# Four cross-attention and feed-forward layers with expert routing and quantised weights

A Trainium2 kernel in raw Bass, and a series of changes to it. Each change is traced through the code, then its result is given.

The kernel keeps the activations `x` in SBUF and runs four layers, each a cross-attention over 77 context rows followed by a feed-forward block, with one instruction stream per engine. PE does matmuls and transposes into eight PSUM banks, split into the rings `S` (four banks), `TR` (two) and `O` (two); each key in `bank_keys` is given a bank and a use count, and `full` and `free` semaphores count fills and releases. In `attention`, for each of eight 128-row tiles, DVE subtracts the row maximum into `pr`, ACT takes the exponential, the pool scales by the reciprocal sums, PE transposes through `TR`, ACT copies to `prT`, and `weighted` multiplies by the values. The semaphores `p_exp`, `p_recip`, `p_ready` and `pT_used` order these steps across engines, and `step` makes DVE wait for its own instruction where a later one reads the result. SP loads weights by DMA and reuses buffers whose earlier readers have finished.

## The inputs

The reference program's inputs, by name, type and shape:

~~~text
x: float32 [2, 512, 128]
ctx_1024: float32 [2, 77, 128]
mask_Bx1xSxS2_if1: int32 [2, 1, 512, 77]
g_xattn: float32 [4]
g_ffn: float32 [4]
L0_xattn_w_sim: float32 [384]
L0_xattn_b_sim: float32 [1]
L0_xattn_W_qv: float32 [512, 128]
L0_xattn_b_qv: float32 [128]
L0_ffn_w1_shared: float32 [128, 512]
L0_ffn_w2_shared: float32 [512, 128]
L0_ffn_w1_routed: float32 [8, 128, 512]
L0_ffn_w2_routed: float32 [8, 512, 128]
L0_ffn_w_router: float32 [128, 8]
L1_xattn_Wq: float32 [128, 1024]
L1_xattn_Wk: float32 [128, 1024]
L1_xattn_Wv: float32 [128, 1024]
L1_xattn_Wo: float32 [1024, 128]
L1_ffn_w1: float32 [512, 128]
L1_ffn_b1: float32 [512]
L1_ffn_w2: float32 [128, 512]
L1_ffn_b2: float32 [128]
L2_xattn_Wq: float32 [128, 128]
L2_xattn_Wk: float32 [128, 128]
L2_xattn_Wv: float32 [128, 128]
L2_xattn_Wo: float32 [128, 128]
L2_xattn_bo: float32 [128]
L2_ffn_w_gate: float32 [512, 128]
L2_ffn_w_up: float32 [512, 128]
L2_ffn_w_down: float32 [128, 512]
L3_xattn_Wq: float32 [128, 128]
L3_xattn_bq: float32 [128]
L3_xattn_Wk: float32 [128, 128]
L3_xattn_bk: float32 [128]
L3_xattn_Wv: float32 [128, 128]
L3_xattn_bv: float32 [128]
L3_ffn_Wr: float32 [128, 8]
L3_ffn_br: float32 [8]
L3_ffn_W1: float32 [8, 128, 512]
L3_ffn_b1: float32 [8, 512]
L3_ffn_W2: float32 [8, 512, 128]
L3_ffn_b2: float32 [8, 128]
~~~

## The kernel

This version passes the check below. Parts that the changes do not touch are left out, as marked.

~~~python
from contextlib import ExitStack
import numpy as np
import concourse.bass as bass
from concourse import mybir
ALU = mybir.AluOpType
ACT = mybir.ActivationFunctionType
F32 = mybir.dt.float32
BF16 = mybir.dt.bfloat16
I32 = mybir.dt.int32
U32 = mybir.dt.uint32
AX = mybir.AxisListType.X
RMAX = bass.bass_isa.ReduceOp.max
RADD = bass.bass_isa.ReduceOp.add
P = 128
B, SEQ, D = 2, 512, 128
TB = SEQ // P
T = B * TB
R = 77
E = 8
FF = 512
C = FF // P
H = 16
HR = H * R
CH = -(-HR // P)
HB = 512 // R
HEADS = [(h, min(h + HB, H)) for h in range(0, H, HB)]
DH1, DH2 = 64, D // H
NK1 = H * DH1 // P
HALVES = [(h0, h1) for half in (0, H // 2) for h0, h1 in ((half, half + HB), (half + HB, half + H // 2))]
TCH = [(c, min(c + 4, CH)) for c in range(0, CH, 4)]
EPS = 1e-5
MAGIC = 1.5 * 2.0 ** 23
MASKED = -(2.0 ** 100)
GUESS = 1593268703.0
QP = 127.0
LAYERS = ["L0x", "L0f", "L1x", "L1f", "L2x", "L2f", "L3x", "L3f"]
class Ring:
    def __init__(self, banks, full, free, keys):
        self.banks, self.full_sems, self.free_sems = banks, full, free
        self.use = {k: (i % len(banks), i // len(banks)) for i, k in enumerate(keys)}
        assert len(self.use) == len(keys)
    def bank(self, key):
        return self.banks[self.use[key][0]]
    def full(self, key):
        return self.full_sems[self.use[key][0]]
    def free(self, key):
        return self.free_sems[self.use[key][0]]
    def reused(self, key):
        return self.use[key][1] > 0
    def freed_before(self, key):
        return self.free(key), self.use[key][1]
    def filled(self, key):
        return self.full(key), self.use[key][1] + 1
    def freed(self, key):
        return self.free(key), self.use[key][1] + 1
def bank_keys():
    s = ["cb0"]
    s += [("kv1", w, i) for w in range(2) for i in range(3)]
    s += [("m1", b, i) for b in range(B) for i in range(len(HALVES))]
    s += [("n1T", b, i) for b in range(B) for i in range(len(HALVES))]
    s += ["kv2", "k3", "m3", "v3"]
    t = [("n1", b, i) for b in range(B) for i in range(len(TCH))]
    t += [("v2", b, i) for b in range(B) for i in range(len(TCH))]
    o = []
    t += [("lnT", "L0x", b) for b in range(B)]
    s += [("sim", b) for b in range(B)]
    s += [("hc", b) for b in range(B)]
    t += [("aT0", b) for b in range(B)]
    s += [("hq", b) for b in range(B)]
    o += [("L0x", b) for b in range(B)]
    t += [("lnT", "L0f", b) for b in range(B)]
    s += [("router", b) for b in range(B)]
    for b in range(B):
        for e in range(E + 1):
            s += [("h0", b, e, c) for c in range(C)]
            o.append(("y0", b, e))
    for layer in ("L1x", "L2x"):
        t += [("lnT", layer, b) for b in range(B)]
        if layer == "L2x":
            s += [("q2", b) for b in range(B)]
        s += [(layer, 0, i) for i in range(len(HEADS))]
        for n in range(T):
            if n + 1 < T:
                s += [(layer, n + 1, i) for i in range(len(HEADS))]
            t += [("pT", layer, n, i) for i in range(len(TCH))]
            if n % TB == 0:
                o.append((layer, n // TB))
            if n % TB == TB - 1 and layer == "L2x":
                o.append(("o2", n // TB))
        if layer == "L1x":
            t += [("xqT", "L1f", b) for b in range(B)]
            s += [("h1", b, c) for b in range(B) for c in range(C)]
            o += [("L1f", b) for b in range(B)]
    t += [("xqT", "L2f", b) for b in range(B)]
    s += [(w, n) for n in range(T) for w in ("gate", "up")]
    t += [("guT", n) for n in range(T)]
    o += [("L2f", b) for b in range(B)]
    t += [("lnT", "L3x", b) for b in range(B)]
    s += [("s3", b) for b in range(B)]
    t += [("aT3", b) for b in range(B)]
    o += [("L3x", b) for b in range(B)]
    t += [("lnT", "L3f", b) for b in range(B)]
    s += [("mean", b) for b in range(B)]
    s += [("pick", b) for b in range(B)]
    s += [("h3", b, c) for b in range(B) for c in range(C)]
    o += [("L3f", b) for b in range(B)]
    return s, t, o
def program(nc, a, out):
    ctx = ExitStack()
    with ctx:
        def sb(name, shape, dt=F32):
            return ctx.enter_context(nc.sbuf_tensor(name, shape, dt))
        def sem(name):
            return ctx.enter_context(nc.semaphore(name))
# ... lines 115 to 143 left out
        ones = sb("ones", [P, P])
        iota8 = sb("iota8", [P, E])
        headmask = sb("headmask", [P, H])
        inv_seq = sb("inv_seq", [P, 1])
        G = sb("G", [P, 8])
        m0 = sb("m0", [P, B, R])
        cb0 = sb("cb0_row", [1, B * R])
        m1 = sb("m1", [P, B, HR])
        n1 = sb("n1", [P, B, CH, D])
        nT = sb("nT", [P, HR])
        kv2T = sb("kv2T", [P, 2, B * R])
        k2blk = sb("k2blk", [P, B, H, R])
        v2 = sb("v2", [P, B, CH, D])
        k3T = sb("k3T", [P, B * R])
        m3 = sb("m3", [P, B * R])
        cb3 = sb("cb3_row", [1, B * R])
        v3 = sb("v3", [R, B, D])
        penalty = sb("penalty", [P, T, R], BF16)
        fw1q = sb("fw1q", [P, FF], BF16)
# ... lines 163 to 183 left out
        logits = sb("logits", [P, B, TB, E])
        top = sb("top", [P, B, TB, 8])
        topi = sb("topi", [P, B, TB, 8], U32)
        topf = sb("topf", [P, B, TB, 8])
        tw = sb("tw", [P, B, 4, TB])
        cw = sb("cw", [P, B, TB, E])
        cw2 = sb("cw2", [P, B, TB, E])
        hT = sb("hT", [P, 2, C, TB * P])
        acc = sb("acc", [P, B, TB, D])
        pr = sb("pr", [P, 2, HR])
        prT = sb("prT", [P, 2, CH, P])
        pmax = sb("pmax", [P, 2, H])
        psums = sb("psums", [P, 2, 2, H])
        xqb = sb("xqb", [P, T, D], BF16)
        xqT = sb("xqT", [P, T * P], BF16)
        hmax = sb("hmax", [P, B * C + 2])
        hall = sb("hall", [P, 2])
        tsc = sb("tsc", [P, 8, T])
        gub = sb("gub", [P, 2, FF], BF16)
        mean3 = sb("mean3", [P, B])
        sc3 = sb("sc3", [1, B, 8])
        top3 = sb("top3", [1, B, 8])
# ... lines 206 to 214 left out
        b2s = wb0[0:1, :, :]
        mask = att[:, :, :, :].rearrange("p b t r -> p (b t) r").bitcast(I32)
        q2T = hqT
        o2T = hqT
        w1s = prodT
        w2s = acc[:, :, :, :].rearrange("p b t d -> p b (t d)")
        ctxTf = ctxT[:, :, :].rearrange("p b r -> p (b r)")
        ex_flat = experts[:, :, :, :].rearrange("p e w n -> p (e w n)")
        b1_flat = b1_3[:, :, :].rearrange("p e c -> p (e c)")
        b2_flat = nT[0:1, 0:E * D]
        def flat(w):
            return w[:, :, :].rearrange("p c k -> p (c k)")
        banks = [ctx.enter_context(nc.psum_tensor(f"bank{i}", [P, 512], F32)) for i in range(8)]
        s_keys, t_keys, o_keys = bank_keys()
        def ring(name, part, keys):
            return Ring(part, [sem(f"{name}{i}_full") for i in range(len(part))],
                        [sem(f"{name}{i}_free") for i in range(len(part))], keys)
        S = ring("S", banks[0:4], s_keys)
        TR = ring("T", banks[4:6], t_keys)
        O = ring("O", banks[6:8], o_keys)
        DMAS = {"x0": 1, "x1": 1, "ctx": 4, "gates": 2, "l0x": 3, "l1x": 4, "l2x": 2, "l3x": 3, "mask": 1,
                "l1f": 4, "l2f": 2, "l3f": 6, **{f"expert{k}": 2 for k in range(E + 1)}}
        ld_sem = {n: sem("loaded_" + n) for n in DMAS}
        def loaded(name):
            return ld_sem[name], 16 * DMAS[name]
# ... lines 240 to 275 left out
        def ln_done(layer, b):
            return ln_ready, 2 * LAYERS.index(layer) + b + 1
        def lnT_done(layer, b):
            return TR.freed(("lnT", layer, b))
        def pT_read(layer, n):
            if n % TB == TB - 1:
                return O.filled((layer, n // TB))
            g = T * (layer == "L2x") + n
            return pT_used, g + 1 - g // TB
        block = ctx.enter_context(nc.Block())
        @block.sync
        def _(sp):
            def ld(name, dst, src):
                sp.dma_start(dst, src).then_inc(ld_sem[name], 16)
            xr = a["x"].rearrange("b (t p) d -> p (b t) d", p=P)
            ld("x0", x[:, 0:TB, :], xr[:, 0:TB, :])
# ... lines 292 to 313 left out
            ld("l1f", fw2[:, :, :], a["fw2"])
            ld("l1f", fb1[:, :], a["fb1"])
            ld("l1f", b2_1[:, :], a["b2_1"].partition_broadcast(P))
            ld("l2f", fw_gu[:, :, :], a["fw_gu"])
            ld("l2f", fw_d[:, :, :], a["fw_d"])
            ld("l3f", wr3[:, :], a["wr3"])
            ld("l3f", br3[:, :], a["br3"])
            ld("l3f", b1_3[:, :, :], a["b1_3"])
            sp.wait_ge(*O.filled(("y0", B - 1, E)))
            ld("l3f", b2_flat, a["b2_3"])
            ld("l3f", experts[:, 0:E, 0, :], a["w1_3"])
            ld("l3f", experts[:, 0:E, 1, :], a["w2_3"])
            outr = out.rearrange("b (t p) d -> p (b t) d", p=P)
            for b in range(B):
                sp.wait_ge(x_final, b + 1)
                sp.dma_start(outr[:, b * TB:b * TB + TB, :], x[:, b * TB:b * TB + TB, :]).then_inc(stored, 16)
            sp.wait_ge(stored, 16 * B)
        @block.gpsimd
        def _(pool):
            pool.dma_start(gates[:, 0:4], a["g_xattn"].partition_broadcast(P)).then_inc(ld_sem["gates"], 16)
            pool.dma_start(gates[:, 4:8], a["g_ffn"].partition_broadcast(P)).then_inc(ld_sem["gates"], 16)
            pool.memset(ident[:, :], 0.0).then_inc(pool_step, 1)
            pool.memset(headmask[:, :], 1.0).then_inc(pool_step, 1)
            pool.memset(ones[:, :], 1.0)
            pool.memset(inv_seq[:, :], 1.0 / SEQ)
            pool.iota(iota8[:, :], pattern=[[1, E]], base=0, channel_multiplier=0,
                      allow_small_or_imprecise_dtypes=True).then_inc(const_ready, 1)
            pool.wait_ge(pool_step, 2)
            pool.affine_select(out=ident[:, :], in_=ident[:, :], compare_op=ALU.not_equal, fill=1.0,
                               base=0, pattern=[[-1, P]], channel_multiplier=1).then_inc(const_ready, 1)
            pool.affine_select(out=headmask[:, :], in_=headmask[:, :], compare_op=ALU.is_ge, fill=0.0,
                               base=0, pattern=[[-DH2, H]], channel_multiplier=1).then_inc(pool_step, 1)
            pool.wait_ge(pool_step, 3)
            pool.affine_select(out=headmask[:, :], in_=headmask[:, :], compare_op=ALU.is_ge, fill=0.0,
                               base=DH2 - 1, pattern=[[DH2, H]], channel_multiplier=-1).then_inc(const_ready, 1)
            pool.wait_ge(const_ready, 2)
            pool.tensor_copy(identb[:, :], ident[:, :]).then_inc(const_ready, 1)
            for b in range(B):
                pool.wait_ge(bmax_ready, b + 1)
                pool.partition_all_reduce(bat[:, b, 1:2], bat[:, b, 0:1], P, RMAX).then_inc(bmax_all, 1)
            pool.wait_ge(wstat_ready, 1)
            pool.partition_all_reduce(wall[:, 0:2], wstat[:, 0:2], P, RMAX)
            pool.partition_all_reduce(wall[:, 2:5], wstat[:, 2:5], P, RADD).then_inc(wall_ready, 1)
            def normalise(layer):
                for n in range(T):
                    pool.wait_ge(p_recip, T * (layer == "L2x") + n + 1)
                    v = pr[:, n % 2, :].rearrange("p (h r) -> p h r", h=H)
                    pool.tensor_tensor(v, v, psums[:, n % 2, 1, :].unsqueeze(2).to_broadcast([P, H, R]),
                                       ALU.mult).then_inc(p_ready, 1)
            normalise("L1x")
            for i in range(2):
                pool.wait_ge(amax_ready, i + 1)
                pool.partition_all_reduce(hall[:, i:i + 1], hmax[:, B * C + i:B * C + i + 1], P,
                                          RMAX).then_inc(amax_all, 1)
            normalise("L2x")
        @block.scalar
        def _(act):
            def copy_out(ring_, key, dst, src):
                act.wait_ge(*ring_.filled(key))
                act.activation(dst, src, ACT.Copy).then_inc(ring_.free(key), 1)
            def copy_chunks(key, dst, c0, c1):
                bank = TR.bank(key)
                act.wait_ge(*TR.filled(key))
                full = min(c1, HR // P)
                ins = act.activation(dst[:, c0:full, :],
                                     bank[:, 0:(full - c0) * P].rearrange("p (c k) -> p c k", k=P), ACT.Copy)
                if full < c1:
                    ins = act.activation(dst[0:HR - full * P, full, :],
                                         bank[0:HR - full * P, (full - c0) * P:(full - c0 + 1) * P], ACT.Copy)
                ins.then_inc(TR.free(key), 1)
            def transposed(layer, b):
                copy_out(TR, ("lnT", layer, b), lnTf[:, b * SEQ:b * SEQ + SEQ], TR.bank(("lnT", layer, b))[:, :])
            def quantised(layer, b):
                copy_out(TR, ("xqT", layer, b), xqT[:, b * SEQ:b * SEQ + SEQ],
                         TR.bank(("xqT", layer, b))[:, :].bitcast(BF16)[:, 0:SEQ])
            act.wait_ge(*loaded("gates"))
            act.activation(G[:, :], gates[:, :], ACT.Tanh).then_inc(gates_ready, 1)
            for w in range(2):
                for i in range(3):
                    n = min(3, NK1 - 3 * i)
                    copy_out(S, ("kv1", w, i), kv1T[:, w, 3 * i:3 * i + n, :],
                             S.bank(("kv1", w, i))[:, 0:n * B * R].rearrange("p (c r) -> p c r", c=n))
            for b in range(B):
                for i, (h0, h1) in enumerate(HALVES):
                    copy_out(S, ("m1", b, i), m1[:, b, h0 * R:h1 * R], S.bank(("m1", b, i))[:, 0:(h1 - h0) * R])
            for b in range(B):
                if b:
                    act.wait_ge(*TR.filled(("n1", b - 1, len(TCH) - 1)))
                for i, (h0, h1) in enumerate(HALVES):
                    copy_out(S, ("n1T", b, i), nT[:, h0 * R:h1 * R], S.bank(("n1T", b, i))[:, 0:(h1 - h0) * R])
                for i, (c0, c1) in enumerate(TCH):
                    copy_chunks(("n1", b, i), n1[:, b, :, :], c0, c1)
            copy_out(S, "kv2", kv2T[:, :, :], S.bank("kv2")[:, 0:2 * B * R].rearrange("p (w r) -> p w r", w=2))
            act.wait_ge(*loaded("l3x"))
            act.wait_ge(*S.filled("k3"))
            act.activation(k3T[:, :], S.bank("k3")[:, 0:B * R], ACT.Identity, bias=b3x[:, 1:2]).then_inc(S.free("k3"), 1)
            act.wait_ge(*S.filled("m3"))
            act.activation(cb3[:, :], S.bank("m3")[0:1, B * R:2 * B * R], ACT.Copy)
            act.activation(m3[:, :], S.bank("m3")[:, 0:B * R], ACT.Copy).then_inc(S.free("m3"), 1)
            copy_out(S, "v3", v3[:, :, :], S.bank("v3")[0:R, 0:B * D].rearrange("r (b d) -> r b d", b=B))
            for b in range(B):
# ... lines 415 to 418 left out
            for b in range(B):
                act.wait_ge(*S.freed(("sim", b)))
                act.activation(att[:, b, :, :], att[:, b, :, :], ACT.Exp).then_inc(att_exp, 1)
                act.wait_ge(bat_sub, b + 1)
                act.activation(bat[:, b, 8:12], bat[:, b, 8:12], ACT.Exp,
# ... lines 424 to 430 left out
            for b in range(B):
                act.wait_ge(gap_ready, b + 1)
                act.activation(tw[:, b, 1, :], tw[:, b, 0, :], ACT.Exp).then_inc(gap_exp, 1)
            for b in range(B):
                for k in range(E + 1):
                    n = b * (E + 1) + k
                    for c in range(C):
                        key = ("h0", b, k, c)
                        act.wait_ge(*S.filled(key))
                        if n >= 2 and c == 0:
                            act.wait_ge(*O.filled(("y0", (n - 2) // (E + 1), (n - 2) % (E + 1))))
                        act.activation(hT[:, n % 2, c, :], S.bank(key)[:, :], ACT.Silu).then_inc(S.free(key), 1)
                    if b == B - 1 and k == 4:
                        transposed("L1x", 0)
            def attention(layer, scale):
                base = T * (layer == "L2x")
                def exps(n):
                    act.wait_ge(*S.freed((layer, n, len(HEADS) - 1)))
                    act.activation(pr[:, n % 2, :], pr[:, n % 2, :], ACT.Exp, scale=scale).then_inc(p_exp, 1)
                if layer == "L2x":
                    for b in range(B):
                        copy_out(S, ("q2", b), q2T[:, b, :], S.bank(("q2", b))[:, :])
                exps(0)
                for n in range(T):
                    if n + 1 < T:
                        exps(n + 1)
                    if n >= 2:
                        act.wait_ge(*pT_read(layer, n - 2))
                    for i, (c0, c1) in enumerate(TCH):
                        copy_chunks(("pT", layer, n, i), prT[:, n % 2, :, :], c0, c1)
                    if layer == "L2x" and n == TB:
                        copy_out(O, ("L2x", 0), o2T[:, 0, :], O.bank(("L2x", 0))[:, :])
                if layer == "L2x":
                    copy_out(O, ("L2x", 1), o2T[:, 1, :], O.bank(("L2x", 1))[:, :])
# ... lines 465 to 469 left out
            for b in range(B):
                for c in range(C):
                    key = ("h1", b, c)
                    act.wait_ge(*S.filled(key))
                    act.activation(hT[:, b, c, :], S.bank(key)[:, :], ACT.Gelu, bias=wsc[:, 4 + c:5 + c],
                                   scale=wsc[:, 2:3]).then_inc(S.free(key), 1)
            for b in range(B):
                transposed("L2x", b)
# ... lines 478 to 509 left out
        def _(pe):
            def acquire(ring_, key):
                if ring_.reused(key):
                    pe.wait_ge(*ring_.freed_before(key))
                return ring_.bank(key)
            def transpose_rows(layer, b):
                key = ("lnT", layer, b)
                bank = acquire(TR, key)
                pe.wait_ge(*ln_done(layer, b))
                for t in range(TB):
                    ins = pe.transpose(bank[:, t * P:t * P + P], ln[:, b * TB + t, :], ident[:, :])
                ins.then_inc(TR.full(key), 1)
            def transpose_quantised(layer, b):
                key = ("xqT", layer, b)
                bank = acquire(TR, key)[:, :].bitcast(BF16)
                pe.wait_ge(xq_ready, B * (layer == "L2f") + b + 1)
                for t in range(TB):
                    ins = pe.transpose(bank[:, t * P:t * P + P], xqb[:, b * TB + t, :], identb[:, :])
                ins.then_inc(TR.full(key), 1)
            def transpose_chunks(key, src, c0, c1, id_):
                bank = acquire(TR, key)
                for c in range(c0, c1):
                    n = min(P, HR - c * P)
                    ins = pe.transpose(bank[0:n, (c - c0) * P:(c - c0 + 1) * P], src[:, c * P:c * P + n], id_[:, :])
                ins.then_inc(TR.full(key), 1)
# ... lines 535 to 537 left out
            pe.wait_ge(*loaded("l1x"))
            for w in range(2):
                for i in range(3):
                    bank = acquire(S, ("kv1", w, i))
                    for c in range(3 * i, min(3 * i + 3, NK1)):
                        ins = pe.matmul(bank[:, (c - 3 * i) * B * R:(c - 3 * i + 1) * B * R],
                                        wkv1[:, w, c * P:c * P + P], ctxTf, start=True, stop=True)
                    ins.then_inc(S.full(("kv1", w, i)), 1)
            def per_head(name, b, w, weight):
                for i, (h0, h1) in enumerate(HALVES):
                    key = (name, b, i)
                    bank = acquire(S, key)
                    pe.wait_ge(*S.freed(("kv1", w, 2)))
                    for h in range(h0, h1):
                        p0, c = DH1 * (h // NK1), h % NK1
                        ins = pe.matmul(bank[:, (h - h0) * R:(h - h0 + 1) * R], weight[p0:p0 + DH1, c, :],
                                        kv1T[p0:p0 + DH1, w, c, b * R:b * R + R], start=True, stop=True)
                    ins.then_inc(S.full(key), 1)
            for b in range(B):
                per_head("m1", b, 0, wqT1)
            pe.wait_ge(const_ready, 4)
            for b in range(B):
                per_head("n1T", b, 1, wo1)
                pe.wait_ge(*S.freed(("n1T", b, len(HALVES) - 1)))
                for i, (c0, c1) in enumerate(TCH):
                    transpose_chunks(("n1", b, i), nT, c0, c1, ident)
            pe.wait_ge(*loaded("l2x"))
            bank = acquire(S, "kv2")
            pe.matmul(bank[:, 0:B * R], w2x[:, 1, :], ctxTf, start=True, stop=True)
            pe.matmul(bank[:, B * R:2 * B * R], w2x[:, 2, :], ctxTf, start=True, stop=True).then_inc(S.full("kv2"), 1)
            pe.wait_ge(*loaded("l3x"))
            bank = acquire(S, "k3")
            pe.matmul(bank[:, 0:B * R], w3x[:, 1, :], ctxTf, start=True, stop=True).then_inc(S.full("k3"), 1)
# ... lines 571 to 634 left out
            def expert_up(b, k):
                for c in range(C):
                    bank = acquire(S, ("h0", b, k, c))
                    pe.matmul(bank[:, :], experts[:, k, 0, c * P:c * P + P], lnTf[:, b * SEQ:b * SEQ + SEQ],
                              start=True, stop=True).then_inc(S.full(("h0", b, k, c)), 1)
# ... lines 640 to 657 left out
            def attention(layer):
                def scores(n):
                    for i, (h0, h1) in enumerate(HEADS):
                        key = (layer, n, i)
                        bank = acquire(S, key)
                        o = bank[:, 0:(h1 - h0) * R]
                        if layer == "L1x":
                            ins = pe.matmul(o, lnT[:, n, :], m1[:, n // TB, h0 * R:h1 * R], start=True, stop=True)
                        else:
                            pe.matmul(o, q2T[:, n // TB, n % TB * P:(n % TB + 1) * P],
                                      k2blk[:, n // TB, h0:h1, :], start=True, stop=False)
                            ins = pe.matmul(o.rearrange("p (h r) -> p h r", h=h1 - h0), identb[:, :],
                                            penalty[:, n, :].unsqueeze(1).to_broadcast([P, h1 - h0, R]),
                                            start=False, stop=True)
                        ins.then_inc(S.full(key), 1)
                def weighted(n):
                    key = (layer, n // TB)
                    bank = acquire(O, key) if n % TB == 0 else O.bank(key)
                    o = bank[:, n % TB * P:(n % TB + 1) * P]
                    pe.wait_ge(*TR.freed(("pT", layer, n, len(TCH) - 1)))
                    for c in range(CH):
                        k = min(P, HR - c * P)
                        w, v = prT[0:k, n % 2, c, :], (n1 if layer == "L1x" else v2)[0:k, n // TB, c, :]
                        l, r = (w, v) if layer == "L1x" else (v, w)
                        ins = pe.matmul(o, l, r, start=(c == 0), stop=(c == CH - 1))
                    ins.then_inc(O.full(key) if n % TB == TB - 1 else pT_used, 1)
                def project(b):
                    bank = acquire(O, ("o2", b))
                    pe.wait_ge(*O.freed(("L2x", b)))
                    for t in range(TB):
                        o = bank[:, t * D:t * D + D]
                        pe.matmul(o, o2T[:, b, t * P:t * P + P], w2x[:, 3, :], start=True, stop=False)
                        ins = pe.matmul(o, ones[0:1, :], row_bo2[:, :], start=False, stop=True)
                    ins.then_inc(O.full(("o2", b)), 1)
                if layer == "L2x":
                    for b in range(B):
                        bank = acquire(S, ("q2", b))
                        pe.wait_ge(*lnT_done("L2x", b))
                        pe.matmul(bank[:, :], w2x[:, 0, :], lnTf[:, b * SEQ:b * SEQ + SEQ],
                                  start=True, stop=True).then_inc(S.full(("q2", b)), 1)
                    pe.wait_ge(pen_ready, 1)
                    pe.wait_ge(*S.freed(("q2", 1)))
                else:
                    for b in range(B):
                        pe.wait_ge(*lnT_done("L1x", b))
                scores(0)
                for n in range(T):
                    if n + 1 < T:
                        scores(n + 1)
                    pe.wait_ge(p_ready, T * (layer == "L2x") + n + 1)
                    for i, (c0, c1) in enumerate(TCH):
                        transpose_chunks(("pT", layer, n, i), pr[:, n % 2, :], c0, c1, ident)
                    if layer == "L2x" and n == TB + 1:
                        project(0)
                    if n >= 1:
                        weighted(n - 1)
                weighted(T - 1)
                if layer == "L2x":
                    project(1)
            transpose_rows("L1x", 1)
            attention("L1x")
            for b in range(B):
                transpose_quantised("L1f", b)
            pe.wait_ge(wq_ready, 1)
            for b in range(B):
                pe.wait_ge(*TR.freed(("xqT", "L1f", b)))
                for c in range(C):
                    bank = acquire(S, ("h1", b, c))
                    pe.matmul(bank[:, :], fw1q[:, c * P:c * P + P], xqT[:, b * SEQ:b * SEQ + SEQ],
                              start=True, stop=True).then_inc(S.full(("h1", b, c)), 1)
            for b in range(B):
                bank = acquire(O, ("L1f", b))
# ... lines 730 to 820 left out
        def _(dve):
            steps = [0]
            def step(ins):
                steps[0] += 1
                ins.then_inc(dve_step, 1)
                dve.wait_ge(dve_step, steps[0])
            def normalise(layer, b, ready=True):
                for t in range(b * TB, b * TB + TB):
                    ins = dve.bn_stats(bn[:, t, :], x[:, t, :])
                step(ins)
                for t in range(b * TB, b * TB + TB):
                    ins = dve.bn_aggr(mv[:, t, :], bn[:, t, :])
                step(ins)
                y, sq = rstd[:, b * TB:b * TB + TB], newton[:, b, 2, :]
                dve.tensor_scalar(newton[:, b, 1, :], mv[:, b * TB:b * TB + TB, 1], EPS, -0.5, ALU.add, ALU.mult)
                step(dve.tensor_scalar(newton[:, b, 0, :], mv[:, b * TB:b * TB + TB, 1], EPS, 0.5, ALU.add, ALU.mult))
                step(dve.tensor_scalar(y.bitcast(I32), newton[:, b, 0, :].bitcast(I32), -0.5, GUESS, ALU.mult, ALU.add))
                for _ in range(3):
                    step(dve.tensor_tensor(sq, y, y, ALU.mult))
                    step(dve.tensor_tensor(sq, sq, newton[:, b, 1, :], ALU.mult))
                    step(dve.scalar_tensor_tensor(y, sq, 1.5, y, ALU.add, ALU.mult))
                for t in range(b * TB, b * TB + TB):
                    ins = dve.tensor_scalar(ln[:, t, :], x[:, t, :], mv[:, t, 0:1], rstd[:, t:t + 1],
                                            ALU.subtract, ALU.mult)
                ins.then_inc(ln_ready, 1)
            def update(key, b, gate, src=None):
                rows = x[:, b * TB:b * TB + TB, :]
                dve.wait_ge(*O.filled(key))
                dve.scalar_tensor_tensor(rows, O.bank(key)[:, :].rearrange("p (t d) -> p t d", t=TB),
                                         G[:, gate:gate + 1], rows, ALU.mult, ALU.add).then_inc(O.free(key), 1)
                dve.wait_ge(*O.freed(key))
            def bc(v, n):
                return v.unsqueeze(2).to_broadcast([P, v.shape[1], n])
# ... lines 854 to 868 left out
                def blocks(w):
                    return kv2T[:, w, b * R:b * R + R].unsqueeze(1).to_broadcast([P, H, R])
# ... lines 871 to 873 left out
            def softmax_in(bank_key, b):
                v = S.bank(bank_key)[:, 0:TB * R].rearrange("p (t r) -> p t r", t=TB)
                dve.wait_ge(*S.filled(bank_key))
                step(dve.tensor_reduce(amax[:, b, :], v, AX, ALU.max))
                dve.tensor_tensor(att[:, b, :, :], v, bc(amax[:, b, :], R), ALU.subtract).then_inc(S.free(bank_key), 1)
            def softmax_out(b, count):
                dve.wait_ge(att_exp, count)
                step(dve.tensor_reduce(asum[:, b, :], att[:, b, :, :], AX, ALU.add))
                step(dve.reciprocal(asum[:, b, :], asum[:, b, :]))
                dve.tensor_tensor(att[:, b, :, :], att[:, b, :, :], bc(asum[:, b, :], R), ALU.mult).then_inc(att_ready, 1)
# ... lines 884 to 932 left out
            def weight_stats():
                dve.wait_ge(*loaded("l1f"))
                dve.wait_ge(*loaded("l2f"))
                for i, (w, op) in enumerate(((fw1[:, :], ALU.max), (flat(fw2), ALU.max), (fw_gu[:, 0, :], ALU.add),
                                             (fw_gu[:, 1, :], ALU.add), (flat(fw_d), ALU.add))):
                    ins = dve.tensor_reduce(wstat[:, i:i + 1], w, AX, op, apply_absolute_value=True)
                ins.then_inc(wstat_ready, 1)
# ... lines 940 to 958 left out
            for b in range(B):
                for k in range(E + 1):
                    key = ("y0", b, k)
                    dve.wait_ge(*O.filled(key))
                    y = O.bank(key)[:, :].rearrange("p (t d) -> p t d", t=TB)
                    if k == 0:
                        dve.tensor_copy(acc[:, b, :, :], y).then_inc(O.free(key), 1)
                    else:
                        dve.wait_ge(*O.freed(("y0", b, k - 1)))
                        for t in range(TB):
                            ins = dve.scalar_tensor_tensor(acc[:, b, t, :], y[:, t, :], cw[:, b, t, k - 1:k],
                                                           acc[:, b, t, :], ALU.mult, ALU.add)
                        ins.then_inc(O.free(key), 1)
                    if b == 0 and k == 3:
                        weight_stats()
                    if b == 0 and k == 5:
                        weight_quantise()
                    if b == 1 and k == 2:
                        normalise("L1x", 0)
                dve.wait_ge(*O.freed(("y0", b, E)))
                rows = x[:, b * TB:b * TB + TB, :]
                step(dve.scalar_tensor_tensor(rows, acc[:, b, :, :], G[:, 4:5], rows, ALU.mult, ALU.add))
            normalise("L1x", 1)
            def attention(layer, finish):
                base = T * (layer == "L2x")
                def less_max(n):
                    if n >= 2:
                        dve.wait_ge(*TR.filled(("pT", layer, n - 2, len(TCH) - 1)))
                    for i, (h0, h1) in enumerate(HEADS):
                        key = (layer, n, i)
                        v = S.bank(key)[:, 0:(h1 - h0) * R].rearrange("p (h r) -> p h r", h=h1 - h0)
                        dve.wait_ge(*S.filled(key))
                        step(dve.tensor_reduce(pmax[:, n % 2, h0:h1], v, AX, ALU.max))
                        dve.tensor_tensor(pr[:, n % 2, h0 * R:h1 * R].rearrange("p (h r) -> p h r", h=h1 - h0), v,
                                          bc(pmax[:, n % 2, h0:h1], R), ALU.subtract).then_inc(S.free(key), 1)
                less_max(0)
                for n in range(T):
                    if n + 1 < T:
                        less_max(n + 1)
                    dve.wait_ge(p_exp, base + n + 1)
                    step(dve.tensor_reduce(psums[:, n % 2, 0, :], pr[:, n % 2, :].rearrange("p (h r) -> p h r", h=H),
                                           AX, ALU.add))
                    dve.reciprocal(psums[:, n % 2, 1, :], psums[:, n % 2, 0, :]).then_inc(p_recip, 1)
                    if n == TB + 2:
                        finish(0)
                finish(1)
            def finish_l1x(b):
                update(("L1x", b), b, 1)
                normalise("L1f", b)
                dve.wait_ge(*ln_done("L1f", b))
                step(dve.tensor_reduce(hmax[:, 2 * b:2 * b + 1], ln[:, b * TB:b * TB + TB, :].rearrange("p t d -> p (t d)"),
                                       AX, ALU.max, apply_absolute_value=True))
            attention("L1x", finish_l1x)
            dve.tensor_tensor(hmax[:, B * C:B * C + 1], hmax[:, 0:1], hmax[:, 2:3], ALU.max).then_inc(amax_ready, 1)
            dve.wait_ge(amax_all, 1)
            step(dve.tensor_scalar(wsc[:, 3:4], hall[:, 0:1], 1e-6, 1.0 / QP, ALU.max, ALU.mult))
            step(dve.reciprocal(wsc[:, 8:9], wsc[:, 3:4]))
            for b in range(B):
                rows = ln[:, b * TB:b * TB + TB, :]
                q = qtmp[:, b, :, :]
                step(dve.tensor_scalar(q, rows, wsc[:, 8:9], MAGIC, ALU.mult, ALU.add))
                dve.tensor_scalar(xqb[:, b * TB:b * TB + TB, :], q, MAGIC, None, ALU.subtract).then_inc(xq_ready, 1)
            step(dve.tensor_tensor(wsc[:, 2:3], wsc[:, 3:4], wsc[:, 0:1], ALU.mult))
            dve.tensor_scalar(wsc[:, 4:8], fb1[:, :], wsc[:, 2:3], None, ALU.mult).then_inc(s1_ready, 1)
            for b in range(B):
                for c in range(C):
                    dve.wait_ge(*S.freed(("h1", b, c)))
                    ins = dve.tensor_reduce(hmax[:, b * C + c:b * C + c + 1], hT[:, b, c, :], AX, ALU.max,
                                            apply_absolute_value=True)
            step(ins)
            dve.tensor_reduce(hmax[:, B * C + 1:B * C + 2], hmax[:, 0:B * C], AX, ALU.max).then_inc(amax_ready, 1)
            dve.wait_ge(amax_all, 2)
            step(dve.tensor_scalar(wsc[:, 9:10], hall[:, 1:2], 1e-6, 1.0 / QP, ALU.max, ALU.mult))
            step(dve.reciprocal(wsc[:, 10:11], wsc[:, 9:10]))
            for b in range(B):
                v = hT[:, b, :, :]
                step(dve.tensor_scalar(v, v, wsc[:, 10:11], MAGIC, ALU.mult, ALU.add))
                dve.tensor_scalar(hqb[:, :, b * SEQ:b * SEQ + SEQ], v, MAGIC, None, ALU.subtract).then_inc(hq_ready, 1)
            step(dve.tensor_scalar(wsc[:, 11:12], wsc[:, 9:10], wsc[:, 1:2], G[:, 5:6], ALU.mult, ALU.mult))
            for b in range(B):
# ... lines 1039 to 1046 left out
            def finish_l2x(b):
# ... lines 1048 to 1057 left out
                step(ins)
                dve.tensor_scalar(xqb[:, ts, :], qtmp[:, b, :, :], MAGIC, QP, ALU.subtract, ALU.min).then_inc(xq_ready, 1)
                dve.tensor_scalar(tsc[:, 3, ts], tsc[:, 0, ts], wsc[:, 15:16], None, ALU.mult)
                dve.tensor_scalar(tsc[:, 2, ts], tsc[:, 0, ts], wsc[:, 14:15], None, ALU.mult).then_inc(tscale_ready, 1)
            attention("L2x", finish_l2x)
            def down_update(m):
                key = ("L2f", m // TB)
                ins = dve.scalar_tensor_tensor(x[:, m, :], O.bank(key)[:, m % TB * D:(m % TB + 1) * D], tsc[:, 6, m:m + 1],
                                               x[:, m, :], ALU.mult, ALU.add)
                return ins
            for n in range(T):
                if n >= 2:
                    dve.wait_ge(*TR.filled(("guT", n - 2)))
                dve.wait_ge(*S.filled(("up", n)))
                dve.wait_ge(*S.freed(("gate", n)))
                g = guf[:, n % 2, :]
                dve.scalar_tensor_tensor(g, S.bank(("up", n))[:, :], tsc[:, 3, n:n + 1], silu[:, n % 2, :],
                                         ALU.mult, ALU.mult).then_inc(S.free(("up", n)), 1)
                dve.wait_ge(*S.freed(("up", n)))
                step(dve.tensor_reduce(tsc[:, 4, n:n + 1], g, AX, ALU.max, apply_absolute_value=True))
                step(dve.tensor_scalar(tsc[:, 4, n:n + 1], tsc[:, 4, n:n + 1], 1e-5, 1.0 / QP, ALU.max, ALU.mult))
                step(dve.reciprocal(tsc[:, 5, n:n + 1], tsc[:, 4, n:n + 1]))
                dve.tensor_scalar(tsc[:, 6, n:n + 1], tsc[:, 4, n:n + 1], wsc[:, 16:17], G[:, 6:7], ALU.mult, ALU.mult)
                step(dve.tensor_scalar(g, g, tsc[:, 5, n:n + 1], MAGIC, ALU.mult, ALU.add))
                dve.tensor_scalar(gub[:, n % 2, :], g, MAGIC, QP, ALU.subtract, ALU.min).then_inc(gub_ready, 1)
            for b in range(B):
                key = ("L2f", b)
                dve.wait_ge(*O.filled(key))
                for m in range(b * TB, b * TB + TB):
                    ins = down_update(m)
                ins.then_inc(O.free(key), 1)
                dve.wait_ge(*O.freed(key))
                normalise("L3x", b)
            for b in range(B):
                softmax_in(("s3", b), b)
# ... lines 1093 to 1097 left out
            for b in range(B):
                dve.wait_ge(*S.filled(("mean", b)))
                dve.tensor_copy(mean3[:, b:b + 1], S.bank(("mean", b))[:, 0:1]).then_inc(S.free(("mean", b)), 1)
            dve.wait_ge(*loaded("l3f"))
            for b in range(B):
                key = ("pick", b)
                dve.wait_ge(*S.filled(key))
                dve.tensor_tensor(sc3[:, b, :], S.bank(key)[0:1, 0:E], br3[:, :], ALU.add).then_inc(S.free(key), 1)
                dve.wait_ge(*S.freed(key))
                step(dve.max(top3[:, b, :], sc3[:, b, :]))
# ... lines 1108 to 1113 left out
            for b in range(B):
                rows, key = x[:, b * TB:b * TB + TB, :], ("L3f", b)
                dve.wait_ge(*O.filled(key))
                dve.scalar_tensor_tensor(rows, O.bank(key)[:, :].rearrange("p (t d) -> p t d", t=TB), G[:, 7:8],
                                         rows, ALU.mult, ALU.add).then_inc(x_final, 1)
def layout(i):
    def rows(w, n):
        return w.reshape(n, 128, -1).transpose(1, 0, 2)
# ... lines 1122 to 1146 left out
def kernel(**inputs):
# ... lines 1148 to 1151 left out
    for name, v in layout(inputs).items():
        v = np.ascontiguousarray(v)
        arrays["in_" + name] = v
        args[name] = nc.dram_tensor("in_" + name, v.shape, mybir.dt.from_np(v.dtype), kind="ExternalInput").ap()
    out = nc.dram_tensor("out_x", (B, SEQ, D), F32, kind="ExternalOutput").ap()
# ... lines 1157 to 1160 left out
~~~

## The check

Each version is built for the chip and then run in the instruction-level simulator with its race detector on. The run must end, and the outputs must be finite and agree with the reference within bounds. A version can fail by a data race (a PSUM bank conflict among them), a semaphore race, a deadlock, NaN or inf, wrong values, a read of memory that it has not written, or a refusal by the build. The simulator fills memory that was never written with NaN and refuses most reads of bytes that still belong to an earlier tile.

## Change 1, to the kernel above

~~~diff
--- before.py
+++ after.py
@@ -78,10 +78,8 @@
         t += [("lnT", layer, b) for b in range(B)]
         if layer == "L2x":
             s += [("q2", b) for b in range(B)]
-        s += [(layer, 0, i) for i in range(len(HEADS))]
+        s += [(layer, n, i) for n in range(T) for i in range(len(HEADS))]
         for n in range(T):
-            if n + 1 < T:
-                s += [(layer, n + 1, i) for i in range(len(HEADS))]
             t += [("pT", layer, n, i) for i in range(len(TCH))]
             if n % TB == 0:
                 o.append((layer, n // TB))
@@ -150,7 +148,6 @@
         cb0 = sb("cb0_row", [1, B * R])
         m1 = sb("m1", [P, B, HR])
         n1 = sb("n1", [P, B, CH, D])
-        nT = sb("nT", [P, HR])
         kv2T = sb("kv2T", [P, 2, B * R])
         k2blk = sb("k2blk", [P, B, H, R])
         v2 = sb("v2", [P, B, CH, D])
@@ -190,10 +187,10 @@
         cw2 = sb("cw2", [P, B, TB, E])
         hT = sb("hT", [P, 2, C, TB * P])
         acc = sb("acc", [P, B, TB, D])
-        pr = sb("pr", [P, 2, HR])
+        pr = sb("pr", [P, 3, HR])
         prT = sb("prT", [P, 2, CH, P])
-        pmax = sb("pmax", [P, 2, H])
-        psums = sb("psums", [P, 2, 2, H])
+        pmax = sb("pmax", [P, 3, H])
+        psums = sb("psums", [P, 3, 2, H])
         xqb = sb("xqb", [P, T, D], BF16)
         xqT = sb("xqT", [P, T * P], BF16)
         hmax = sb("hmax", [P, B * C + 2])
@@ -221,7 +218,8 @@
         ctxTf = ctxT[:, :, :].rearrange("p b r -> p (b r)")
         ex_flat = experts[:, :, :, :].rearrange("p e w n -> p (e w n)")
         b1_flat = b1_3[:, :, :].rearrange("p e c -> p (e c)")
-        b2_flat = nT[0:1, 0:E * D]
+        nT = pr[:, 2, :]
+        b2_flat = m1[:, :, :].rearrange("p b n -> p (b n)")[0:1, 0:E * D]
         def flat(w):
             return w[:, :, :].rearrange("p c k -> p (c k)")
         banks = [ctx.enter_context(nc.psum_tensor(f"bank{i}", [P, 512], F32)) for i in range(8)]
@@ -320,9 +318,10 @@
             ld("l3f", br3[:, :], a["br3"])
             ld("l3f", b1_3[:, :, :], a["b1_3"])
             sp.wait_ge(*O.filled(("y0", B - 1, E)))
-            ld("l3f", b2_flat, a["b2_3"])
             ld("l3f", experts[:, 0:E, 0, :], a["w1_3"])
             ld("l3f", experts[:, 0:E, 1, :], a["w2_3"])
+            sp.wait_ge(*O.filled(("L1x", B - 1)))
+            ld("l3f", b2_flat, a["b2_3"])
             outr = out.rearrange("b (t p) d -> p (b t) d", p=P)
             for b in range(B):
                 sp.wait_ge(x_final, b + 1)
@@ -357,8 +356,8 @@
             def normalise(layer):
                 for n in range(T):
                     pool.wait_ge(p_recip, T * (layer == "L2x") + n + 1)
-                    v = pr[:, n % 2, :].rearrange("p (h r) -> p h r", h=H)
-                    pool.tensor_tensor(v, v, psums[:, n % 2, 1, :].unsqueeze(2).to_broadcast([P, H, R]),
+                    v = pr[:, n % 3, :].rearrange("p (h r) -> p h r", h=H)
+                    pool.tensor_tensor(v, v, psums[:, n % 3, 1, :].unsqueeze(2).to_broadcast([P, H, R]),
                                        ALU.mult).then_inc(p_ready, 1)
             normalise("L1x")
             for i in range(2):
@@ -446,7 +445,7 @@
                 base = T * (layer == "L2x")
                 def exps(n):
                     act.wait_ge(*S.freed((layer, n, len(HEADS) - 1)))
-                    act.activation(pr[:, n % 2, :], pr[:, n % 2, :], ACT.Exp, scale=scale).then_inc(p_exp, 1)
+                    act.activation(pr[:, n % 3, :], pr[:, n % 3, :], ACT.Exp, scale=scale).then_inc(p_exp, 1)
                 if layer == "L2x":
                     for b in range(B):
                         copy_out(S, ("q2", b), q2T[:, b, :], S.bank(("q2", b))[:, :])
@@ -701,16 +700,17 @@
                     for b in range(B):
                         pe.wait_ge(*lnT_done("L1x", b))
                 scores(0)
+                scores(1)
                 for n in range(T):
-                    if n + 1 < T:
-                        scores(n + 1)
-                    pe.wait_ge(p_ready, T * (layer == "L2x") + n + 1)
-                    for i, (c0, c1) in enumerate(TCH):
-                        transpose_chunks(("pT", layer, n, i), pr[:, n % 2, :], c0, c1, ident)
+                    if n + 2 < T:
+                        scores(n + 2)
                     if layer == "L2x" and n == TB + 1:
                         project(0)
                     if n >= 1:
                         weighted(n - 1)
+                    pe.wait_ge(p_ready, T * (layer == "L2x") + n + 1)
+                    for i, (c0, c1) in enumerate(TCH):
+                        transpose_chunks(("pT", layer, n, i), pr[:, n % 3, :], c0, c1, ident)
                 weighted(T - 1)
                 if layer == "L2x":
                     project(1)
@@ -988,17 +988,17 @@
                         key = (layer, n, i)
                         v = S.bank(key)[:, 0:(h1 - h0) * R].rearrange("p (h r) -> p h r", h=h1 - h0)
                         dve.wait_ge(*S.filled(key))
-                        step(dve.tensor_reduce(pmax[:, n % 2, h0:h1], v, AX, ALU.max))
-                        dve.tensor_tensor(pr[:, n % 2, h0 * R:h1 * R].rearrange("p (h r) -> p h r", h=h1 - h0), v,
-                                          bc(pmax[:, n % 2, h0:h1], R), ALU.subtract).then_inc(S.free(key), 1)
+                        step(dve.tensor_reduce(pmax[:, n % 3, h0:h1], v, AX, ALU.max))
+                        dve.tensor_tensor(pr[:, n % 3, h0 * R:h1 * R].rearrange("p (h r) -> p h r", h=h1 - h0), v,
+                                          bc(pmax[:, n % 3, h0:h1], R), ALU.subtract).then_inc(S.free(key), 1)
                 less_max(0)
                 for n in range(T):
                     if n + 1 < T:
                         less_max(n + 1)
                     dve.wait_ge(p_exp, base + n + 1)
-                    step(dve.tensor_reduce(psums[:, n % 2, 0, :], pr[:, n % 2, :].rearrange("p (h r) -> p h r", h=H),
+                    step(dve.tensor_reduce(psums[:, n % 3, 0, :], pr[:, n % 3, :].rearrange("p (h r) -> p h r", h=H),
                                            AX, ALU.add))
-                    dve.reciprocal(psums[:, n % 2, 1, :], psums[:, n % 2, 0, :]).then_inc(p_recip, 1)
+                    dve.reciprocal(psums[:, n % 3, 1, :], psums[:, n % 3, 0, :]).then_inc(p_recip, 1)
                     if n == TB + 2:
                         finish(0)
                 finish(1)
~~~

`pr`, `pmax` and `psums` get three slots, `nT` moves onto `pr[:, 2, :]`, `b2_flat` moves onto `m1`, and PE runs `scores` two tiles ahead with `weighted(n - 1)` before the transposes. Two things are to be checked: whether every PE wait in `attention` is met by work not queued behind it, and whether `nT` and `m1` have no pending reader when overwritten.

PE issues `scores(0)` and `scores(1)`, then per trip `scores(n + 2)`, `weighted(n - 1)`, the `p_ready` wait and the transposes. With four `S` banks and three keys per tile, `scores(n + 2)` needs `less_max(n)` and `less_max(n + 1)`; the latter waits for `pT` of tile n - 1, transposed one trip earlier. `weighted(n - 1)` needs ACT's copies of that tile, behind `exps(n)` and `pT_read` of tile n - 3, all fed by earlier trips. `p_ready` count n + 1 needs `less_max(n + 1)` and `exps(n)`, whose scores are issued. `project(0)` at n = 5 needs `weighted(3)` from trip 4. Each of these waits rests on earlier PE work.

The `n1` transposes read `nT` before `attention` starts on PE. `less_max(2)`, first in `attention` to write `pr[:, 2, :]`, waits for `pT` of tile 0, and the Trainium skill's page "TensorE: Matmul & The Clock Gate" has matmuls complete in program order. `m1` is read by the `L1x` scores; SP waits for `O.filled(("L1x", B - 1))`, raised by `weighted(7)` after all of them. The `l3f` loads still number six.

Verdict: it passes the check.

Result: the version passed the check.

## Change 2, to the kernel above

~~~diff
--- before.py
+++ after.py
@@ -26,7 +26,6 @@
 HEADS = [(h, min(h + HB, H)) for h in range(0, H, HB)]
 DH1, DH2 = 64, D // H
 NK1 = H * DH1 // P
-HALVES = [(h0, h1) for half in (0, H // 2) for h0, h1 in ((half, half + HB), (half + HB, half + H // 2))]
 TCH = [(c, min(c + 4, CH)) for c in range(0, CH, 4)]
 EPS = 1e-5
 MAGIC = 1.5 * 2.0 ** 23
@@ -56,8 +55,8 @@
 def bank_keys():
     s = ["cb0"]
     s += [("kv1", w, i) for w in range(2) for i in range(3)]
-    s += [("m1", b, i) for b in range(B) for i in range(len(HALVES))]
-    s += [("n1T", b, i) for b in range(B) for i in range(len(HALVES))]
+    s += [("m1", b, i) for b in range(B) for i in range(len(HEADS))]
+    s += [("n1T", b, i) for b in range(B) for i in range(len(HEADS))]
     s += ["kv2", "k3", "m3", "v3"]
     t = [("n1", b, i) for b in range(B) for i in range(len(TCH))]
     t += [("v2", b, i) for b in range(B) for i in range(len(TCH))]
@@ -394,12 +393,12 @@
                     copy_out(S, ("kv1", w, i), kv1T[:, w, 3 * i:3 * i + n, :],
                              S.bank(("kv1", w, i))[:, 0:n * B * R].rearrange("p (c r) -> p c r", c=n))
             for b in range(B):
-                for i, (h0, h1) in enumerate(HALVES):
+                for i, (h0, h1) in enumerate(HEADS):
                     copy_out(S, ("m1", b, i), m1[:, b, h0 * R:h1 * R], S.bank(("m1", b, i))[:, 0:(h1 - h0) * R])
             for b in range(B):
                 if b:
                     act.wait_ge(*TR.filled(("n1", b - 1, len(TCH) - 1)))
-                for i, (h0, h1) in enumerate(HALVES):
+                for i, (h0, h1) in enumerate(HEADS):
                     copy_out(S, ("n1T", b, i), nT[:, h0 * R:h1 * R], S.bank(("n1T", b, i))[:, 0:(h1 - h0) * R])
                 for i, (c0, c1) in enumerate(TCH):
                     copy_chunks(("n1", b, i), n1[:, b, :, :], c0, c1)
@@ -544,21 +543,21 @@
                                         wkv1[:, w, c * P:c * P + P], ctxTf, start=True, stop=True)
                     ins.then_inc(S.full(("kv1", w, i)), 1)
             def per_head(name, b, w, weight):
-                for i, (h0, h1) in enumerate(HALVES):
+                for i, (h0, h1) in enumerate(HEADS):
                     key = (name, b, i)
                     bank = acquire(S, key)
                     pe.wait_ge(*S.freed(("kv1", w, 2)))
                     for h in range(h0, h1):
-                        p0, c = DH1 * (h // NK1), h % NK1
-                        ins = pe.matmul(bank[:, (h - h0) * R:(h - h0 + 1) * R], weight[p0:p0 + DH1, c, :],
-                                        kv1T[p0:p0 + DH1, w, c, b * R:b * R + R], start=True, stop=True)
+                        p0 = DH1 * (h % 2)
+                        ins = pe.matmul(bank[:, (h - h0) * R:(h - h0 + 1) * R], weight[p0:p0 + DH1, h // 2, :],
+                                        kv1T[p0:p0 + DH1, w, h // 2, b * R:b * R + R], start=True, stop=True)
                     ins.then_inc(S.full(key), 1)
             for b in range(B):
                 per_head("m1", b, 0, wqT1)
             pe.wait_ge(const_ready, 4)
             for b in range(B):
                 per_head("n1T", b, 1, wo1)
-                pe.wait_ge(*S.freed(("n1T", b, len(HALVES) - 1)))
+                pe.wait_ge(*S.freed(("n1T", b, len(HEADS) - 1)))
                 for i, (c0, c1) in enumerate(TCH):
                     transpose_chunks(("n1", b, i), nT, c0, c1, ident)
             pe.wait_ge(*loaded("l2x"))
@@ -1077,9 +1076,10 @@
                 step(dve.tensor_reduce(tsc[:, 4, n:n + 1], g, AX, ALU.max, apply_absolute_value=True))
                 step(dve.tensor_scalar(tsc[:, 4, n:n + 1], tsc[:, 4, n:n + 1], 1e-5, 1.0 / QP, ALU.max, ALU.mult))
                 step(dve.reciprocal(tsc[:, 5, n:n + 1], tsc[:, 4, n:n + 1]))
-                dve.tensor_scalar(tsc[:, 6, n:n + 1], tsc[:, 4, n:n + 1], wsc[:, 16:17], G[:, 6:7], ALU.mult, ALU.mult)
                 step(dve.tensor_scalar(g, g, tsc[:, 5, n:n + 1], MAGIC, ALU.mult, ALU.add))
                 dve.tensor_scalar(gub[:, n % 2, :], g, MAGIC, QP, ALU.subtract, ALU.min).then_inc(gub_ready, 1)
+                dve.tensor_scalar(tsc[:, 6, n:n + 1], tsc[:, 4, n:n + 1], wsc[:, 16:17], G[:, 6:7], ALU.mult, ALU.mult)
+            step(dve.tensor_copy(tsc[:, 7, :], tsc[:, 6, :]))
             for b in range(B):
                 key = ("L2f", b)
                 dve.wait_ge(*O.filled(key))
~~~

`HEADS` replaces `HALVES`, `per_head` takes its operands from `h % 2` and `h // 2`, and the `tsc[:, 6, n:n + 1]` write moves after `gub`, with a closing copy into `tsc[:, 7, :]`. Two things are to be checked: whether matmuls from different `p0` row groups never write one bank concurrently, and whether the last `tsc[:, 6, n:n + 1]` write completes before `tensor_copy` reads it.

`HEADS[0]` is (0, 6), so the first `per_head` call sends h = 0 to 5 into the bank of `("m1", 0, 0)`. That key has index 7 in `s` (one `cb0`, six `kv1` before it), hence `banks[3]`. `p0 = DH1 * (h % 2)` gives 0 for h = 0 and 64 for h = 1. Both operands span 64 partitions, so the matmuls are different row tiles, and they write columns 0:77 and 77:154 of the same 128 output partitions. The `acquire` and `kv1` waits stand before the head loop; the two matmuls are adjacent.

The Trainium skill's page "PSUM — Partial Sum Buffer" says that different row tiles may not write one bank and quadrant at the same time, and that software must synchronise them. Being issued one after the other does not: row tiles run concurrently. The two writes collide.

The `tsc[:, 6, n:n + 1]` write of n = 7 is a second fault: `tensor_copy` reads it with no `dve_step` wait between. It lies in the `L2f` loop, after the `L1x` attention that consumes `m1`, so the bank collision is met first.

Verdict: it fails with a data race.

Result: the version failed with a data race.

~~~text
PsumBankConflict: PSUM bank conflict (core 0): PE WRITE(bank3) and the earlier PE WRITE(bank3) both use PSUM bank 3, partitions 0-31, and nothing orders them: the earlier instruction is PE instruction #18 and engine PE is only synchronized with PE instructions through #9. PSUM collision: two Tensor Engine matmuls from different row tiles (stationary operands at SBUF partitions 0 and 64, tiling mode 64x128) write the same PSUM bank quadrant (partitions 0-127 and 0-127) without ordering. The PE array runs different row tiles of one tiling mode concurrently; on trn2 this is NRT error 1004 (PSUM_COLLISION) at 4 or more fp32 columns per matmul and silently wrong sums at 1-2 columns. Order the two with a semaphore wait, or put them on different banks. (neuron-cc's scheduler fences such pairs, in a pass concourse does not run; Tile serializes the accesses to each PSUM bank.)
[cut]
~~~

## Change 3, on top of change 1

~~~diff
--- before.py
+++ after.py
@@ -78,8 +78,10 @@
         t += [("lnT", layer, b) for b in range(B)]
         if layer == "L2x":
             s += [("q2", b) for b in range(B)]
-        s += [(layer, n, i) for n in range(T) for i in range(len(HEADS))]
+        s += [(layer, 0, i) for i in range(len(HEADS))]
         for n in range(T):
+            if n + 1 < T:
+                s += [(layer, n + 1, i) for i in range(len(HEADS))]
             t += [("pT", layer, n, i) for i in range(len(TCH))]
             if n % TB == 0:
                 o.append((layer, n // TB))
@@ -982,8 +984,8 @@
             def attention(layer, finish):
                 base = T * (layer == "L2x")
                 def less_max(n):
-                    if n >= 2:
-                        dve.wait_ge(*TR.filled(("pT", layer, n - 2, len(TCH) - 1)))
+                    if n >= 3:
+                        dve.wait_ge(*TR.filled(("pT", layer, n - 3, len(TCH) - 1)))
                     for i, (h0, h1) in enumerate(HEADS):
                         key = (layer, n, i)
                         v = S.bank(key)[:, 0:(h1 - h0) * R].rearrange("p (h r) -> p h r", h=h1 - h0)
~~~

`bank_keys` lists the attention score keys through the earlier nested form again, and `less_max(n)` waits for the `pT` transposes of tile `n - 3` instead of `n - 2`. Two things are to be checked: whether the last reader of `pr[:, n % 3, :]` has finished before `less_max(n)` overwrites it, and whether the `S` key order matches the order in which PE acquires the banks.

Before tile n, slot `n % 3` belongs to tile n - 3. Its `exps` and `normalise` end before its transposes through `p_exp`, `p_recip` and `p_ready`, so PE is its last reader. `less_max(n)` waits for `TR.filled(("pT", layer, n - 3, len(TCH) - 1))`, raised by the tile's tenth transpose, and PE matmuls complete in program order, so all ten reads are over. For n below 3 other waits serve. In `L1x`, `less_max(2)` waits for `S.filled` of `scores(2)`, which PE issues after the `n1` transposes of `nT`. In `L2x`, `finish_l1x(1)` has already waited for `("L1x", 1)`, filled by `weighted(7)` behind the transposes of tiles 5, 6 and 7.

The nested form appends three keys for tile 0, then in trips 0 to 6 three for tile n + 1: 24 keys in tile order, since `t` and `o` are separate lists. PE acquires `scores(0)`, `scores(1)`, then `scores(n + 2)`, the same order. Reuse four keys back falls on `(n, 2)`, `(n + 1, 0)` and `(n + 1, 1)`, freed by `less_max` on scores already issued.

Verdict: it passes the check.

Result: the version passed the check.

## Change 4, on top of change 1

~~~diff
--- before.py
+++ after.py
@@ -982,8 +982,8 @@
             def attention(layer, finish):
                 base = T * (layer == "L2x")
                 def less_max(n):
-                    if n >= 2:
-                        dve.wait_ge(*TR.filled(("pT", layer, n - 2, len(TCH) - 1)))
+                    if n >= 3:
+                        dve.wait_ge(*TR.filled(("pT", layer, n - 3, len(TCH) - 1)))
                     for i, (h0, h1) in enumerate(HEADS):
                         key = (layer, n, i)
                         v = S.bank(key)[:, 0:(h1 - h0) * R].rearrange("p (h r) -> p h r", h=h1 - h0)
~~~

`less_max(n)` now waits for the `pT` transposes of tile `n - 3`, from the fourth tile on, instead of those of tile `n - 2`. Two things are to be checked: whether all readers of `pr[:, n % 3, :]` from tile `n - 3` have finished before `less_max(n)` overwrites it, and whether the `n1` transposes have finished reading `nT` before `less_max(2)` writes `pr[:, 2, :]`.

`less_max(n)` writes `pr[:, n % 3, :]`, last used by tile n - 3. Of that tile, `exps` precedes `normalise` through `p_exp` and `p_recip`, and PE waits for `p_ready` before its transposes. The new wait, `TR.filled(("pT", layer, n - 3, len(TCH) - 1))`, counts an increment on the tile's last transpose; PE matmuls complete in program order, so it covers all three chunks and, through `p_ready`, the pool. Across layers, tiles 5, 6 and 7 of `L1x` hold slots 2, 0 and 1. DVE's `finish_l1x(1)` waits for `O.filled(("L1x", 1))`, raised by `weighted(7)` behind their transposes, before `L2x` starts.

`less_max(2)` now has no `TR` wait, and in `L1x` slot 2 is the buffer that `nT` names. PE issues the `n1` transposes that read `nT` during setup, and `scores(2)` later in the same queue. Before its write to `pr`, `less_max(2)` executes `dve.wait_ge(*S.filled(key))` on a key that `scores(2)` fills. Program-order completion puts every `n1` transpose before that fill, and PE had waited for ACT's `nT` copies before transposing.

Verdict: it passes the check.

Result: the version passed the check.

## Change 5, to the kernel above

~~~diff
--- before.py
+++ after.py
@@ -982,8 +982,8 @@
             def attention(layer, finish):
                 base = T * (layer == "L2x")
                 def less_max(n):
-                    if n >= 2:
-                        dve.wait_ge(*TR.filled(("pT", layer, n - 2, len(TCH) - 1)))
+                    if n >= 3:
+                        dve.wait_ge(*TR.filled(("pT", layer, n - 3, len(TCH) - 1)))
                     for i, (h0, h1) in enumerate(HEADS):
                         key = (layer, n, i)
                         v = S.bank(key)[:, 0:(h1 - h0) * R].rearrange("p (h r) -> p h r", h=h1 - h0)
~~~

With `pr` still two slots deep, `less_max(n)` waits for the `pT` transposes of tile `n - 3`, from the fourth tile on, instead of `n - 2`. Two things are to be checked: whether the transposes of tile `n - 2` have finished reading `pr[:, n % 2, :]` before `less_max(n)` overwrites it, and whether the pool's `normalise` has finished with `psums[:, n % 2, 1, :]` before its rewrite.

PE's trip n - 2 issues the transposes of tile n - 2, reading `pr[:, n % 2, :]`; its trip n - 1 opens with `scores(n)`. `less_max(n)` executes `dve.wait_ge(*S.filled(key))` for a key of `scores(n)` before each write to `pr`. PE matmuls, transposes included, complete in program order, so that fill comes after all ten transposes of tile n - 2. This covers n = 2 as well: `scores(2)` in trip 1 follows the transposes of tile 0 in trip 0. The narrower `TR.filled` wait removes no needed edge. For tiles 0 and 1 of `L2x`, `finish_l1x(1)` has waited for `weighted(7)`.

`normalise` for tile n - 2 reads `psums[:, n % 2, 1, :]` and raises `p_ready` to n - 1 within the layer. PE waits for that count before transposing tile n - 2, hence before `scores(n)`. DVE rewrites the slot in its trip n, after `less_max(n)` in trip n - 1 has waited for the `scores(n)` fill. The chain pool, `p_ready`, PE, `S.filled`, DVE puts the read before the rewrite.

Verdict: it passes the check.

Result: the version passed the check.
